# A change to a kernel

A Trainium2 kernel in raw Bass. Each change is traced through the code before it is run; then its result is given, and at the end why.

## The inputs

The reference program's inputs, by name, type and shape:

~~~text
x: float32 [32, 32, 512]
ctx_768: float32 [32, 257, 384]
mask_BxS_bk0: bool [32, 32]
L0_xattn_Wq: float32 [512, 512]
L0_xattn_Wkv: float32 [1024, 384]
L0_attn_Wq: float32 [512, 1024]
L0_attn_bq: float32 [1024]
L0_attn_Wk: float32 [512, 1024]
L0_attn_bk: float32 [1024]
L0_attn_Wv: float32 [512, 1024]
L0_attn_bv: float32 [1024]
L0_attn_Wb: float32 [512, 16]
L0_attn_bb: float32 [16]
L0_attn_Wfd: float32 [512, 16]
L0_attn_bfd: float32 [16]
L0_attn_fast_decay_bias: float32 [16]
L0_attn_Wsd: float32 [512, 16]
L0_attn_bsd: float32 [16]
L0_attn_slow_decay_bias: float32 [16]
L0_attn_Wfg: float32 [512, 16]
L0_attn_bfg: float32 [16]
L0_attn_Wsg: float32 [512, 16]
L0_attn_bsg: float32 [16]
L0_attn_Wg: float32 [512, 1024]
L0_attn_bg: float32 [1024]
L0_attn_onorm_w: float32 [64]
L0_attn_Wo: float32 [1024, 512]
L0_attn_bo: float32 [512]
L0_attn_resonance_flux: float32 []
L0_ffn_router_w: float32 [512, 8]
L0_ffn_gate_proj: float32 [8, 512, 1408]
L0_ffn_up_proj: float32 [8, 512, 1408]
L0_ffn_down_proj: float32 [8, 1408, 512]
~~~

## The kernel

This version passes the check below. Parts that the changes do not touch are left out, as marked.

~~~python
from contextlib import ExitStack
import concourse.bass as bass
from concourse import mybir
F32 = mybir.dt.float32
F32R = mybir.dt.float32r
U8 = mybir.dt.uint8
ALU = mybir.AluOpType
ACT = mybir.ActivationFunctionType
AX = mybir.AxisListType
P = 128
B, N, C = 32, 32, 512
TOK = B * N
NT = TOK // P
# ... lines 14 to 21 left out
HALF = TOK // 2
TH = HALF // P
# ... lines 24 to 26 left out
E, F = 8, 1408
FC = F // P
NG = 5
EPS = 1e-5
class Chain:
    def __init__(self, eng, sem):
        self.eng, self.sem, self.n, self.base = eng, sem, 0, 0
    def link(self, ins):
        self.n += 1
        ins.then_inc(self.sem, 1)
        self.eng.wait_ge(self.sem, self.base + self.n)
def layer_norm(nc, tag, x_nat, xnT, ident, psum, row_scale=None, residual_T=None, before=None, after=None):
    with ExitStack() as ctx:
        sb = lambda name, shape: ctx.enter_context(nc.sbuf_tensor(tag + name, shape, F32))
        sem = lambda name: ctx.enter_context(nc.semaphore(tag + name))
        stats, mv = sb("stats", [P, NT, 6]), sb("mv", [P, NT, 2])
        var, std, rs = sb("var", [P, NT]), sb("std", [P, NT]), sb("rs", [P, NT])
        xn = sb("xn", [P, NT, C])
# ... lines 45 to 47 left out
        with nc.Block() as block:
# ... lines 49 to 57 left out
            def _(dve):
# ... lines 59 to 61 left out
                for t in range(NT):
                    if residual_T is not None:
                        dve.wait_ge(res_ready, t + 1)
                        nc.vector.tensor_tensor(x_nat[:, t, :], x_nat[:, t, :], psum[2 + t % 2], ALU.add).then_inc(added, 1)
                        dve.wait_ge(added, t + 1)
                    ins = nc.vector.bn_stats(stats[:, t, :], x_nat[:, t, :])
                ch.link(ins)
                for t in range(NT):
                    ins = nc.vector.bn_aggr(mv[:, t, :], stats[:, t, :])
                ch.link(ins)
                nc.vector.tensor_scalar(var[:, :], mv[:, :, 1], EPS, None, ALU.add).then_inc(var_ready, 1)
# ... lines 73 to 76 left out
                for t in range(NT):
                    nc.vector.tensor_scalar(xn[:, t, :], x_nat[:, t, :], mv[:, t, 0:1], rs[:, t:t + 1],
                                            ALU.subtract, ALU.mult).then_inc(xn_ready, 1)
            @block.scalar
            def _(act):
                act.wait_ge(var_ready, 1)
                nc.scalar.activation(std[:, :], var[:, :], ACT.Sqrt).then_inc(std_ready, 1)
                for t in range(NT):
                    act.wait_ge(tr_done, t + 1)
                    nc.scalar.copy(xnT[:, :, t * P:(t + 1) * P],
                                   psum[t % 2].rearrange("p (k n) -> p k n", k=KC)).then_inc(copied, 1)
            @block.tensor
            def _(pe):
                if "tensor" in b:
                    b["tensor"](pe)
                if residual_T is not None:
                    for t in range(NT):
# ... lines 94 to 99 left out
                for t in range(NT):
# ... lines 101 to 106 left out
                if after is not None:
                    pe.wait_ge(copied, NT)
                    after(pe)
def cross_attention(nc, d, ps, ident, x_nat, xnT, mask_scale):
    with ExitStack() as ctx:
        sb = lambda name, shape: ctx.enter_context(nc.sbuf_tensor(name, shape, F32))
        sem = lambda name: ctx.enter_context(nc.semaphore(name))
# ... lines 114 to 120 left out
        mask_u8 = ctx.enter_context(nc.sbuf_tensor("mask_u8", [P, NT], U8))
        x_in, w_in, consts, vl_done, vl_copied, vl_out = (sem("x_in"), sem("xw_in"), sem("consts"), sem("vl_done"),
                                                          sem("vl_copied"), sem("vl_out"))
        def load(sp):
            sp.dma_start(x_nat[:, :, :], d["x"].rearrange("(t p) c -> p t c", p=P)).then_inc(x_in, 16)
# ... lines 126 to 132 left out
        def constants(pool):
# ... lines 134 to 136 left out
            nc.gpsimd.affine_select(out=ident[:, :], in_=ident[:, :], compare_op=ALU.not_equal, fill=1.0, base=0,
# ... lines 138 to 154 left out
        layer_norm(nc, "n1_", x_nat, xnT, ident, ps, row_scale=mask_scale[:, :],
# ... lines 156 to 175 left out
        layer_norm(nc, "n2_", x_nat, xnT, ident, ps, residual_T=oT)
def attend(nc, d, ps, ident, wkv, block_mask, qT, oT, vl_out):
    with ExitStack() as ctx:
        sb = lambda name, shape: ctx.enter_context(nc.sbuf_tensor(name, shape, F32))
        sem = lambda name: ctx.enter_context(nc.semaphore(name))
# ... lines 181 to 196 left out
        def batches(eng, step):
            step(0, 0, 0)
            with eng.Fori(0, B // 2 - 1) as i:
# ... lines 200 to 202 left out
        first = lambda b: isinstance(b, int) and b == 0
        with nc.Block() as block:
            @block.sync
            def _(sp):
                def step(b, s):
                    sp.dma_start(ctxT[s][:, :, :], d["ctxT"][bass.ds(b, 1), :, :].rearrange("a (k p) m -> p (a k) m", p=P)
                                 ).then_inc(ctx_in[s], 16)
                    sp.dma_start(v_tail[s][:, :], d["v_last"][bass.ds(b, 1), :]).then_inc(ctx_in[s], 16)
# ... lines 211 to 218 left out
            def _(pe):
                def keys_values(b, s, r):
# ... lines 221 to 228 left out
                    if not (isinstance(b, int) and b < 2):
# ... lines 230 to 241 left out
                def apply(b, s, values_ahead):
# ... lines 243 to 255 left out
                    for c in range(KC):
                        cols = slice(c * P, (c + 1) * P)
                        for m in range(2):
                            pe.matmul(ps[7][:, cols], val[s][:, m, cols], probT[s][:, m, cols], start=(m == 0), stop=False)
                        mm = pe.matmul(ps[7][:, cols], v_tail[s][:, cols], probT_tail[s][:, cols], start=False, stop=True)
# ... lines 261 to 266 left out
                with pe.Fori(0, B // 2 - 1) as i:
# ... lines 268 to 275 left out
            def _(act):
                def step(b, s, r):
                    for c in range(KC):
                        act.wait_ge(k_done, b * KC + c + 1)
                        nc.scalar.copy(kT[s][:, c, :], ps[c][:, 0:M]).then_inc(k_copied, 1)
                    if not (isinstance(b, int) and b < 2):
                        act.wait_ge(o_done, b - 1)
                    for m in range(2):
                        act.wait_ge(v_done, b * 2 + m + 1)
                        nc.scalar.copy(val[s][:, m, :], ps[4 + m]).then_inc(v_copied, 1)
# ... lines 286 to 291 left out
            def _(dve):
                def spread_queries(b, s):
                    if not (isinstance(b, int) and b < 2):
                        dve.wait_ge(s_done, (b - 1) * KC)
                    q = qT[:, :, bass.ds(b * N, N)]
# ... lines 297 to 309 left out
                def take(b, s):
# ... lines 311 to 319 left out
                    nc.vector.tensor_reduce(oT[:, :, bass.ds(b * N, N)], o_masked[:, :, :, :].rearrange("p c h n -> p c n h"),
                                            AX.X, ALU.add).then_inc(o_taken, 1)
# ... lines 322 to 326 left out
                with dve.Fori(0, B // 2 - 1) as i:
# ... lines 328 to 334 left out
def project(nc, d, ps, ident, xnT, v_nat):
    with ExitStack() as ctx:
        sb = lambda name, shape: ctx.enter_context(nc.sbuf_tensor(name, shape, F32))
        sem = lambda name: ctx.enter_context(nc.semaphore(name))
# ... lines 339 to 358 left out
        with nc.Block() as block:
            @block.sync
            def _(sp):
# ... lines 362 to 373 left out
                for t in range(NT):
# ... lines 375 to 383 left out
                for s in range(2):
                    sp.wait_ge(gram_out[s], 16 * NT // 2)
# ... lines 386 to 393 left out
            def tile_cols(t):
                return slice((t % TH) * P, (t % TH + 1) * P)
            @block.tensor
            def _(pe):
                for hf in range(2):
                    cols = slice(hf * HALF, (hf + 1) * HALF)
                    n = hf * JOBS
                    for part in (0, 1, 3, 2):
                        if hf == 0:
                            pe.wait_ge(w_in[part], [64, 16, 16, 16 * (2 * NG + 2)][part])
                        for c in range(HC if part < 3 else 1):
                            if n >= 3:
                                pe.wait_ge(pj_used, n - 2)
                            for k in range(KC):
                                if part < 3:
                                    mm = pe.matmul(ps[PJ_BANK[n % 3]], w[part][:, k, c * P:(c + 1) * P], xnT[:, k, cols],
                                                   start=(k == 0), stop=(k == KC - 1))
                                else:
                                    mm = pe.matmul(ps[PJ_BANK[n % 3]][0:NG * H, :], w_gates[:, k, :], xnT[:, k, cols],
# ... lines 413 to 423 left out
                    for t in range(hf * TH, (hf + 1) * TH):
# ... lines 425 to 447 left out
            def take_pair(eng, copy, a, t, j):
# ... lines 449 to 454 left out
                if j == 6:
                    copy(v_nat[:, t, a * 512:(a + 1) * 512], bank).then_inc(used, 1)
                    return
                for b in range(BT):
# ... lines 459 to 465 left out
                    ins = copy(dst, src)
                ins.then_inc(used, 1)
            @block.vector
            def _(dve):
                dve.wait_ge(w_in[3], 16 * (2 * NG + 2))
                nc.vector.tensor_tensor(g_bias[:, :], g_bias[:, :], g_bias2[:, :], ALU.add).then_inc(bias_done, 1)
                for hf in range(2):
# ... lines 473 to 479 left out
                    for t in range(hf * TH, (hf + 1) * TH):
# ... lines 481 to 483 left out
            def _(act):
                for hf in range(2):
                    cols = slice(hf * HALF, (hf + 1) * HALF)
                    if hf:
                        act.wait_ge(pair_done, hf * TH * PAIRS)
                    n = hf * JOBS
                    for part in (0, 1, 3, 2):
                        for c in range(HC if part < 3 else 1):
                            act.wait_ge(pj_done, n + 1)
                            if part == 3:
                                act.wait_ge(bias_done, 1)
                                nc.scalar.activation(gates[:, cols], ps[PJ_BANK[n % 3]][0:NG * H, :], ACT.Sigmoid,
# ... lines 496 to 501 left out
                    for t in range(hf * TH, (hf + 1) * TH):
                        for j in range(PAIRS):
                            take_pair(act, nc.scalar.copy, 1, t, j)
def recurrence(nc, d, hf):
    with ExitStack() as ctx:
        sb = lambda name, shape: ctx.enter_context(nc.sbuf_tensor(f"{name}_{hf}", shape, F32))
        sem = lambda name: ctx.enter_context(nc.semaphore(f"{name}_{hf}"))
# ... lines 509 to 540 left out
        with nc.Block() as block:
# ... lines 542 to 560 left out
            def _(pool):
# ... lines 562 to 569 left out
                for t in range(N):
# ... lines 571 to 578 left out
                    nc.gpsimd.tensor_tensor(outsum[:, :, 0:m], outs[:, :, 0, 0:m], outs[:, :, 1, 0:m], ALU.add).then_inc(out_done, 1)
# ... lines 580 to 591 left out
            def _(dve):
# ... lines 593 to 599 left out
                ts(rkq[:, :, 0, :], diag(0), 1e-6, None, ALU.add)
                ts(rkq[:, :, 1, :], gt[:, :, NG, :], 1e-6, None, ALU.add).then_inc(sq_ready, 1)
                rf1 = rf[:, 0:1]
                ts(mix[:, 0, 2:3], rf1, 0.0, 1.0, ALU.mult, ALU.add)
                ts(mix[:, 2, 4:5], rf1, 0.0, 1.0, ALU.mult, ALU.add)
# ... lines 605 to 610 left out
                link(ts(mix[:, 1, 3:4], rf1, rf1, 1.0, ALU.mult, ALU.add))
                nc.vector.tensor_copy(mix[:, :, 5:8], mix[:, :, 2:5])
                red(mix[:, :, 8:9], mix[:, :, 2:5], AX.X, ALU.add)
                nc.vector.scalar_tensor_tensor(mix[:, :, 0], mix[:, :, 2], 2.0, mix[:, :, 3], ALU.mult, ALU.add)
                link(nc.vector.scalar_tensor_tensor(mix[:, :, 1], mix[:, :, 4], 2.0, mix[:, :, 3], ALU.mult, ALU.add))
# ... lines 616 to 629 left out
                for i in range(2, 5):
                    for s in range(SG):
                        nc.vector.scalar_tensor_tensor(cf[:, s, :, i], beta[:, s, :], -2.0, kap[:, s, :], ALU.mult, ALU.add)
# ... lines 633 to 640 left out
                for t in range(N):
                    m = 2 * t
                    if t:
# ... lines 644 to 649 left out
                        link(red(pred[:, :, 0:t], prod[:, :, 0:t, 0:m], AX.X, ALU.add))
# ... lines 651 to 656 left out
                        link(red(vp[:, :, 0:t + 1], prod[:, :, 0:t + 1, 0:t], AX.X, ALU.add))
# ... lines 658 to 660 left out
                    if t:
# ... lines 662 to 665 left out
                        link(red(z[:, :, 2:5], dots[:, :, :, 0:t], AX.X, ALU.add))
                    link(tt(zz[:, :, :, :], wz[:, :, t, :, :], bc(z[:, :, None, :], [SG, 3, 9]), ALU.mult))
                    link(red(n2[:, :, :], zz[:, :, :, :], AX.X, ALU.add))
# ... lines 669 to 673 left out
                    nc.vector.scalar_tensor_tensor(psi[u][:, :, 0, 0:w], phi[:, :, 1, 0:w], rf1, phi[:, :, 0, 0:w], ALU.mult, ALU.add)
                    nc.vector.scalar_tensor_tensor(psi[u][:, :, 1, 0:w], phi[:, :, 0, 0:w], rf1, phi[:, :, 1, 0:w], ALU.mult, ALU.add)
# ... lines 676 to 685 left out
def outputs(nc, d, ps, x_nat, xnT, v_nat):
    with ExitStack() as ctx:
        sb = lambda name, shape: ctx.enter_context(nc.sbuf_tensor(name, shape, F32))
        sem = lambda name: ctx.enter_context(nc.semaphore(name))
# ... lines 690 to 700 left out
        ss_done, rms_done, inv_done, normed, y_done, y_used = (sem("ss_done"), sem("rms_done"), sem("oinv_done"), sem("normed"),
                                                               sem("y_done"), sem("y_used"))
        x_bias = sem("x_bias")
        with nc.Block() as block:
            @block.sync
            def _(sp):
# ... lines 707 to 712 left out
                for t in range(NT):
# ... lines 714 to 732 left out
            def _(pe):
# ... lines 734 to 744 left out
                for t in range(NT):
                    s = t % 2
                    pe.wait_ge(t_in[s], 16 * 3 * BT * (t // 2 + 1))
                    if t:
                        pe.wait_ge(y_used, t)
# ... lines 750 to 777 left out
            def _(act):
# ... lines 779 to 784 left out
                for t in range(NT):
                    act.wait_ge(u_done, t + 1)
                    for i in range(BT):
                        nc.scalar.copy(u[:, i, :], ps[i]).then_inc(u_copied, 1)
# ... lines 789 to 803 left out
            def _(dve):
                dve.wait_ge(w_in, 96)
                dve.wait_ge(g_used, 2 * HC)
                for t in range(NT):
                    nc.vector.tensor_tensor(x_nat[:, t, :], x_nat[:, t, :], bo[:, :], ALU.add).then_inc(x_bias, 1)
# ... lines 809 to 818 left out
                    dve.wait_ge(rms_done, 2 * (t + 1))
                    nc.vector.reciprocal(o_rms[:, :, :], o_rms[:, :, :]).then_inc(inv_done, 1)
                    dve.wait_ge(inv_done, t + 1)
                    dve.wait_ge(o_gated, 4 * (t + 1))
                    nc.vector.scalar_tensor_tensor(o_g[:, :, :], o_rms[:, :, :], w_norm[:, 0:1], o_g[:, :, :],
                                                   ALU.mult, ALU.mult).then_inc(normed, 1)
                    dve.wait_ge(y_done, t + 1)
                    dve.wait_ge(x_bias, t + 1)
                    nc.vector.tensor_tensor(x_nat[:, t, :], x_nat[:, t, :], ps[2], ALU.add).then_inc(y_used, 1)
def delta_rule(nc, d, ps, ident, x_nat, xnT):
    with nc.sbuf_tensor("v_nat", [P, NT, H * DK], F32) as v_nat:
        project(nc, d, ps, ident, xnT, v_nat)
        for hf in range(2):
            recurrence(nc, d, hf)
        outputs(nc, d, ps, x_nat, xnT, v_nat)
    layer_norm(nc, "n3_", x_nat, xnT, ident, ps)
SCRATCH = {"v_last": (B, C), "gram": (TOK, H * 3 * N), "gates": ((NG + 1) * H, TOK),
           "coef": (B * H, N * 2 * N), "outw": (B * H, 2 * N * N)}
def route(nc, d, ps, xnT, weight):
    with ExitStack() as ctx:
        sb = lambda name, shape: ctx.enter_context(nc.sbuf_tensor(name, shape, F32))
        sem = lambda name: ctx.enter_context(nc.semaphore(name))
        router = sb("router", [P, KC, E])
        order = sb("order", [P, E])
        s, best, at_best, first = sb("s", [P, NT, E]), sb("best", [P, NT]), sb("at_best", [P, NT, E]), sb("first", [P, NT])
        top, chosen, left, e = sb("top", [P, NT, E]), sb("chosen", [P, NT, E]), sb("left", [P, NT, E]), sb("expd", [P, NT, E])
        total = sb("r_total", [P, NT])
        w_in, consts, scored, own, shifted, exp_done = sem("rt_in"), sem("rt_consts"), sem("scored"), sem("rt_own"), sem("shifted"), sem("rt_exp")
        wide = lambda ap: ap[:, :, None].to_broadcast([P, NT, E])
        with nc.Block() as block:
            @block.sync
            def _(sp):
                sp.dma_start(router[:, :, :], d["router_w"].rearrange("(k p) e -> p k e", p=P)).then_inc(w_in, 16)
            @block.gpsimd
            def _(pool):
                for x in range(E):
                    nc.gpsimd.memset(order[:, x:x + 1], float(E - x)).then_inc(consts, 1)
            @block.tensor
            def _(pe):
                pe.wait_ge(w_in, 16)
                for t in range(NT):
                    for k in range(KC):
                        mm = pe.matmul(ps[0][:, t * E:(t + 1) * E], xnT[:, k, t * P:(t + 1) * P], router[:, k, :],
                                       start=(k == 0), stop=(k == KC - 1))
                mm.then_inc(scored, 1)
            @block.scalar
            def _(act):
                act.wait_ge(shifted, 1)
                nc.scalar.activation(e[:, :, :], e[:, :, :], ACT.Exp).then_inc(exp_done, 1)
            @block.vector
            def _(dve):
                link = Chain(dve, own).link
                tt, red = nc.vector.tensor_tensor, nc.vector.tensor_reduce
                dve.wait_ge(scored, 1)
                dve.wait_ge(consts, E)
                link(nc.vector.tensor_copy(s[:, :, :], ps[0][:, 0:NT * E].rearrange("p (t e) -> p t e", e=E)))
                link(nc.vector.tensor_copy(left[:, :, :], s[:, :, :]))
                for rank in range(2):
                    link(red(best[:, :], left[:, :, :], AX.X, ALU.max))
                    if rank == 0:
                        tt(e[:, :, :], s[:, :, :], wide(best), ALU.subtract).then_inc(shifted, 1)
                    link(tt(at_best[:, :, :], left[:, :, :], wide(best), ALU.is_equal))
                    link(tt(at_best[:, :, :], at_best[:, :, :], order[:, None, :].to_broadcast([P, NT, E]), ALU.mult))
                    link(red(first[:, :], at_best[:, :, :], AX.X, ALU.max))
                    link(tt(top[:, :, :], at_best[:, :, :], wide(first), ALU.is_equal))
                    if rank == 0:
                        link(nc.vector.tensor_copy(chosen[:, :, :], top[:, :, :]))
                        link(nc.vector.scalar_tensor_tensor(left[:, :, :], top[:, :, :], -3e38, left[:, :, :], ALU.mult, ALU.add))
                    else:
                        link(tt(chosen[:, :, :], chosen[:, :, :], top[:, :, :], ALU.add))
                dve.wait_ge(exp_done, 1)
                link(tt(e[:, :, :], e[:, :, :], chosen[:, :, :], ALU.mult))
                link(red(total[:, :], e[:, :, :], AX.X, ALU.add))
                link(nc.vector.reciprocal(total[:, :], total[:, :]))
                link(tt(weight[:, :, :], e[:, :, :], wide(total), ALU.mult))
def experts(nc, d, ps, ident, x_nat, xnT, out):
    with ExitStack() as ctx:
        sb = lambda name, shape, dt=F32: ctx.enter_context(nc.sbuf_tensor(name, shape, dt))
        sem = lambda name: ctx.enter_context(nc.semaphore(name))
        weight = sb("weight", [P, NT, E])
# ... lines 899 to 906 stand in the diff
        h_lo = [sb(f"h_lo{s}", [P, HALF], F32R) for s in range(2)]
        raw_in = [sem(f"raw_in{s}") for s in range(2)]
        xh_done, xl_done, wh_done, wl_done = sem("xh_done"), sem("xl_done"), sem("wh_done"), sem("wl_done")
        gate_done, up_done, silu_done, hid_done, hh_done, hl_done, down_done, y_used, stored = (
            sem("gate_done"), sem("up_done"), sem("silu_done"), sem("hid_done"), sem("hh_done"), sem("hl_done"),
            sem("down_done"), sem("ey_used"), sem("stored"))
        STEPS = 2 * FC
        with nc.Block() as block:
            @block.sync
            def _(sp):
                for g in range(E * STEPS):
                    e, f, s = g // STEPS, g % FC, g % 2
                    if g >= 2:
                        sp.wait_ge(wl_done, g - 1)
                        sp.wait_ge(wh_done, g - 1)
                    cols = slice(f * P, (f + 1) * P)
                    for n, src in enumerate(("gate_proj", "up_proj")):
                        sp.dma_start(raw[s][:, n, :].rearrange("p (k f) -> p k f", k=KC),
                                     d[src][e][:, cols].rearrange("(k p) f -> p k f", p=P)).then_inc(raw_in[s], 16)
                    sp.dma_start(raw[s][:, 2, :], d["down_proj"][e][cols, :]).then_inc(raw_in[s], 16)
                sp.wait_ge(y_used, E * NT + TH)
                sp.dma_start(out.rearrange("b n c -> (b n) c").rearrange("(t p) c -> p t c", p=P), x_nat[:, :, :]).then_inc(stored, 16)
                sp.wait_ge(stored, 16)
            @block.tensor
            def _(pe):
                def gate_up(base, n):
                    hf, u = n // FC, n % 2
                    pe.wait_ge(silu_done, base + n + 1)
                    pe.wait_ge(hid_done, base + n + 1)
                    pe.wait_ge(wh_done, base + n + 1)
# ... lines 937 to 943 stand in the diff
                            mm = pe.matmul(bank, lo, xh, start=False, stop=(k == KC - 1))
                        mm.then_inc(done, 1)
                def down(base, e, n):
                    hf, f, u = n // FC, n % FC, n % 2
                    pe.wait_ge(hh_done, base + n + 1)
                    pe.wait_ge(hl_done, base + n + 1)
                    for j in range(TH):
# ... lines 951 to 959 stand in the diff
                with pe.Fori(0, E) as e:
                    base = e * STEPS
                    gate_up(base, 0)
                    for n in range(STEPS):
                        if n + 1 < STEPS:
                            gate_up(base, n + 1)
                        down(base, e, n)
# ... lines 967 to 977 stand in the diff
                    nc.scalar.activation(silu[u][:, :], ps[u], ACT.Silu).then_inc(silu_done, 1)
# ... lines 979 to 1004 stand in the diff
                    dve.wait_ge(up_done, base + n + 1)
                    dve.wait_ge(silu_done, base + n + 3)
                    if not (isinstance(base, int) and base + n < 2):
                        dve.wait_ge(down_done, (base + n - 1) * TH)
                    nc.vector.tensor_tensor(hid[u][:, :], silu[u][:, :], ps[2 + u], ALU.mult).then_inc(hid_done, 1)
                    dve.wait_ge(hh_done, base + n + 1)
                    nc.vector.tensor_tensor(h_lo[u][:, :], hid[u][:, :], h_hi[u][:, :].bitcast(F32), ALU.subtract).then_inc(hl_done, 1)
                def add(base, e, hf):
                    for j in range(TH):
                        t = hf * TH + j
                        dve.wait_ge(down_done, (base + (hf + 1) * FC - 1) * TH + j + 1)
                        nc.vector.scalar_tensor_tensor(x_nat[:, t, :], ps[4 + j], weight[:, t, bass.ds(e, 1)], x_nat[:, t, :],
                                                       ALU.mult, ALU.add).then_inc(y_used, 1)
                def expert(base, e, last):
                    for n in range(STEPS):
                        hidden(base, n)
# ... lines 1021 to 1027 stand in the diff
                for k in range(KC):
                    dve.wait_ge(xh_done, k + 1)
                    nc.vector.tensor_tensor(x_lo[:, k, :], xnT[:, k, :], x_hi[:, k, :].bitcast(F32), ALU.subtract).then_inc(xl_done, 1)
                split_weights(0, 0)
                split_weights(1, 1)
                expert(0, 0, False)
                with dve.Fori(1, E - 1) as e:
                    expert(e * STEPS, e, False)
                expert((E - 1) * STEPS, E - 1, True)
def perceiver_layer(nc, d, out):
    with ExitStack() as ctx:
        sb = lambda name, shape: ctx.enter_context(nc.sbuf_tensor(name, shape, F32))
        ps = [ctx.enter_context(nc.psum_tensor(f"bank{i}", [P, 512], F32))[:, :] for i in range(8)]
        ident = sb("ident", [P, P])
        x_nat = sb("x_nat", [P, NT, C])
        xnT = sb("xnT", [P, KC, TOK])
        mask_scale = sb("mask_scale", [P, NT])
        cross_attention(nc, d, ps, ident, x_nat, xnT, mask_scale)
        delta_rule(nc, d, ps, ident, x_nat, xnT)
        experts(nc, d, ps, ident, x_nat, xnT, out)
def kernel(**inputs):
    import numpy as np
    import concourse.bacc as bacc
    from concourse.bass_utils import run_bass_kernel_spmd as run
    a = {k: np.asarray(v) for k, v in inputs.items()}
    lay = np.ascontiguousarray
    arrays = {
        "x": lay(a["x"].reshape(TOK, C)),
        "mask": lay(a["mask_BxS_bk0"].reshape(NT, P).T),
        "ctxT": lay(a["ctx_768"].transpose(0, 2, 1)),
        "ctx_last": lay(a["ctx_768"][:, M - 1, :].T),
        "wqT": lay(a["L0_xattn_Wq"].T),
        "wkvT": lay(a["L0_xattn_Wkv"].T),
    }
    for name in ("Wq", "Wk", "Wv", "Wg", "Wo", "Wb", "Wfd", "Wsd", "Wfg", "Wsg"):
        arrays[name] = lay(a["L0_attn_" + name])
    for name in ("bq", "bk", "bv", "bg"):
        arrays[name] = lay(a["L0_attn_" + name].reshape(HC, P).T)
    for name in ("bb", "bfd", "bsd", "bfg", "bsg", "fast_decay_bias", "slow_decay_bias", "onorm_w"):
        arrays[name] = lay(a["L0_attn_" + name].reshape(-1, 1))
    arrays["bo"] = lay(a["L0_attn_bo"].reshape(1, C))
    arrays["rf"] = lay(a["L0_attn_resonance_flux"].reshape(1, 1))
    for name in ("router_w", "gate_proj", "up_proj", "down_proj"):
        arrays[name] = lay(a["L0_ffn_" + name])
    nc = bacc.Bacc("TRN2", target_bir_lowering=False, num_devices=1)
    d = {k: nc.dram_tensor("in_" + k, v.shape, mybir.dt.from_np(v.dtype), kind="ExternalInput").ap()
         for k, v in arrays.items()}
    for name, shape in SCRATCH.items():
        d[name] = nc.dram_tensor("scratch_" + name, shape, F32, kind="Internal").ap()
    out = nc.dram_tensor("out", (B, N, C), F32, kind="ExternalOutput").ap()
    perceiver_layer(nc, d, out)
    r = run(nc, [{"in_" + k: v for k, v in arrays.items()}], core_ids=[0])
    return r.results[0]["out"]
~~~

## The check

Each version is built for the chip and then run in the instruction-level simulator with its race detector on. The run must end, and the outputs must be finite and agree with the reference within bounds. A version can fail by a data race, a semaphore race, a deadlock, NaN or inf, wrong values, a read of memory that it has not written, or a refusal by the build. The simulator fills memory that was never written with NaN and refuses most reads of bytes that still belong to an earlier tile.

## Change 1, to the kernel above

~~~diff
--- before.py
+++ after.py
@@ -899,8 +899,8 @@
         route(nc, d, ps, xnT, weight)
         x_hi, x_lo = sb("x_hi", [P, KC, TOK], F32R), sb("x_lo", [P, KC, TOK], F32R)
         raw = [sb(f"w_raw{s}", [P, 3, 512]) for s in range(2)]
-        w_hi = [sb(f"w_hi{s}", [P, 3, 512], F32R) for s in range(2)]
-        w_lo = [sb(f"w_lo{s}", [P, 3, 512], F32R) for s in range(2)]
+        w_hi = [sb(f"w_hi{s}", [P, 3, 512], F32R) for s in range(4)]
+        w_lo = [sb(f"w_lo{s}", [P, 3, 512], F32R) for s in range(4)]
         silu = [sb(f"silu{s}", [P, HALF]) for s in range(2)]
         hid = [sb(f"hid{s}", [P, HALF]) for s in range(2)]
         h_hi = [sb(f"h_hi{s}", [P, HALF], F32R) for s in range(2)]
@@ -937,7 +937,7 @@
                     pe.wait_ge(wl_done, base + n + 1)
                     for w, bank, done in ((0, ps[u], gate_done), (1, ps[2 + u], up_done)):
                         for k in range(KC):
-                            hi, lo = w_hi[u][:, w, k * P:(k + 1) * P], w_lo[u][:, w, k * P:(k + 1) * P]
+                            hi, lo = w_hi[n % 4][:, w, k * P:(k + 1) * P], w_lo[n % 4][:, w, k * P:(k + 1) * P]
                             xh, xl = (x[:, k, hf * HALF:(hf + 1) * HALF] for x in (x_hi, x_lo))
                             pe.matmul(bank, hi, xh, start=(k == 0), stop=False)
                             pe.matmul(bank, hi, xl, start=False, stop=False)
@@ -951,9 +951,9 @@
                         if f == 0:
                             pe.wait_ge(y_used, e * NT + hf * TH + j + 1)
                         cols = slice(j * P, (j + 1) * P)
-                        pe.matmul(ps[4 + j], h_hi[u][:, cols], w_hi[u][:, 2, :], start=(f == 0), stop=False)
-                        pe.matmul(ps[4 + j], h_hi[u][:, cols], w_lo[u][:, 2, :], start=False, stop=False)
-                        pe.matmul(ps[4 + j], h_lo[u][:, cols], w_hi[u][:, 2, :], start=False,
+                        pe.matmul(ps[4 + j], h_hi[u][:, cols], w_hi[n % 4][:, 2, :], start=(f == 0), stop=False)
+                        pe.matmul(ps[4 + j], h_hi[u][:, cols], w_lo[n % 4][:, 2, :], start=False, stop=False)
+                        pe.matmul(ps[4 + j], h_lo[u][:, cols], w_hi[n % 4][:, 2, :], start=False,
                                   stop=(f == FC - 1)).then_inc(down_done, 1)
                 pe.wait_ge(xh_done, KC)
                 pe.wait_ge(xl_done, KC)
@@ -967,11 +967,12 @@
             @block.scalar
             def _(act):
                 def split_weights(g, u, r):
-                    act.wait_ge(raw_in[u], (r + 1) * 48)
-                    if not (isinstance(g, int) and g < 2):
-                        act.wait_ge(down_done, (g - 1) * TH)
-                    nc.scalar.copy(w_hi[u][:, :, :], raw[u][:, :, :]).then_inc(wh_done, 1)
-                def hidden(g, u, ahead, r):
+                    act.wait_ge(raw_in[u % 2], (r + 1) * 48)
+                    if not (isinstance(g, int) and g < 4):
+                        act.wait_ge(down_done, (g - 3) * TH)
+                    nc.scalar.copy(w_hi[u][:, :, :], raw[u % 2][:, :, :]).then_inc(wh_done, 1)
+                def hidden(g, v, ahead, r):
+                    u = v % 2
                     act.wait_ge(gate_done, g + 1)
                     if not (isinstance(g, int) and g < 2):
                         act.wait_ge(hid_done, g + 1)
@@ -979,26 +980,26 @@
                     act.wait_ge(hid_done, g + 3)
                     nc.scalar.copy(h_hi[u][:, :], hid[u][:, :]).then_inc(hh_done, 1)
                     if ahead:
-                        split_weights(g + 2, u, r + 1)
+                        split_weights(g + 2, (v + 2) % 4, r + 1)
                 act.sem_inc(silu_done, 2)
                 for k in range(KC):
                     nc.scalar.copy(x_hi[:, k, :], xnT[:, k, :]).then_inc(xh_done, 1)
                 split_weights(0, 0, 0)
                 split_weights(1, 1, 0)
-                hidden(0, 0, True, 0)
-                hidden(1, 1, True, 0)
-                with act.Fori(1, E * STEPS // 2 - 1) as i:
-                    for u in range(2):
-                        hidden(i * 2 + u, u, True, i)
-                for u in range(2):
-                    hidden(E * STEPS - 2 + u, u, False, 0)
+                for v in range(4):
+                    hidden(v, v, True, v // 2)
+                with act.Fori(1, E * STEPS // 4 - 1) as i:
+                    for v in range(4):
+                        hidden(i * 4 + v, v, True, i * 2 + v // 2)
+                for v in range(4):
+                    hidden(E * STEPS - 4 + v, v, v < 2, E * STEPS // 2 - 2 + v // 2)
             @block.vector
             def _(dve):
                 def split_weights(g, u):
                     dve.wait_ge(wh_done, g + 1)
-                    if not (isinstance(g, int) and g < 2):
-                        dve.wait_ge(down_done, (g - 1) * TH)
-                    nc.vector.tensor_tensor(w_lo[u][:, :, :], raw[u][:, :, :], w_hi[u][:, :, :].bitcast(F32),
+                    if not (isinstance(g, int) and g < 4):
+                        dve.wait_ge(down_done, (g - 3) * TH)
+                    nc.vector.tensor_tensor(w_lo[u][:, :, :], raw[u % 2][:, :, :], w_hi[u][:, :, :].bitcast(F32),
                                             ALU.subtract).then_inc(wl_done, 1)
                 def hidden(base, n):
                     u = n % 2
@@ -1021,7 +1022,7 @@
                         if n == FC:
                             add(base, e, 0)
                         if not (last and n >= STEPS - 2):
-                            split_weights(base + n + 2, n % 2)
+                            split_weights(base + n + 2, (n + 2) % 4)
                     add(base, e, 1)
                 dve.sem_inc(hid_done, 2)
                 dve.sem_inc(y_used, TH)
~~~

### Trace

1. Hunks in order.
- Allocation: `w_hi` and `w_lo` go from two to four buffers each.
- `gate_up`: PE reads slot `n % 4` instead of `u`, weights 0 and 1.
- `down`: PE reads slot `n % 4`, weight 2, for banks 4 to 7.
- ACT `split_weights`: `raw[u % 2]`, `w_hi[u]`, with the `down_done` wait loosened from `(g - 1) * TH` to `(g - 3) * TH`. ACT `hidden` takes `v`, with `u = v % 2`.
- ACT driver: split target `(v + 2) % 4`, and a loop of four steps per trip.
- DVE `split_weights`: the same looser wait, and `raw[u % 2]`.
- DVE `expert`: slot `(n + 2) % 4`.

2. Space. TOK = 1024, HALF = 512, NT = 8, TH = 4, FC = 11, STEPS = 22, KC = 4. Bytes per partition: `x_nat` and `xnT` 32 KiB, `x_hi` and `x_lo` 32, `raw` 12, the eight weight buffers 48, `silu`, `hid`, `h_hi` and `h_lo` 16. With small tensors the total is near 141 KiB, against about 208 KiB usable. It fits.

3. ACT trip counts. The prologue runs g = 0..3. `Fori(1, 43)` gives i = 1..42, so g = 4..171. The tail runs g = 172..175, and splits ahead only for v = 0, 1, which are g = 174 and 175. All 176 steps are covered, and ACT's split of step g always lands in slot g % 4: 4i + v + 2 modulo 4 is `(v + 2) % 4`.

4. `raw_in` targets. Step g is use g // 2 of its raw buffer and needs (g // 2 + 1) * 48. For g = 2, r = 0 + 1 and the target is 96. In the loop, r + 1 = 2i + v//2 + 1 = (g + 2) // 2. In the tail, step 174 gets r = 87, and 174 // 2 = 87. SP refills a buffer only after `wl_done` and `wh_done` reach g - 1, meaning both splits of step g - 2 are done. Counts agree.

5. Does the looser wait expose `h_hi`? Previously ACT's split also held it back to down of earlier steps. Now ACT writes `h_hi[u]` for g after `act.wait_ge(hid_done, g + 3)`. With the initial increment of 2, that means DVE has written hid of step g, and DVE first did `dve.wait_ge(down_done, (base + n - 1) * TH)`, so down of step g - 2 is complete. `h_lo` follows that same wait on DVE. For PSUM, `gate_up` waits for silu and hid of step g - 2. These reuses remain closed.

6. Expert 0, slots. PE reads n % 4 with g = n. DVE uses `(n + 2) % 4` for g = n + 2, and ACT uses g % 4. All agree. ACT's overwrite for g = 4 waits `down_done` >= 4, so down(0) has released slot 0. At g = 20, slot 0, the wait is 68, covering down(16). Nothing is wrong within this expert.

7. Do the slots still agree when n restarts at 0? STEPS = 22, and 22 % 4 = 2. ACT counts globally, while PE and DVE count inside an expert.
- g = 22 (e = 1, n = 0): ACT writes `w_hi[2]`. DVE does this split at n = 20 of expert 0, slot 22 % 4 = 2. PE then reads `w_hi[0]` and `w_lo[0]`, which still hold step 20.
- g = 23: the splits fill slot 3, PE reads slot 1.
- g = 24 (n = 2): ACT writes `w_hi[0]`. DVE at n = 0 writes `w_lo[2]` and subtracts `w_hi[2]`, which holds step 22, from the raw weights of step 24. PE reads slot 2.

With two buffers the restart did no harm because 22 is even. With four buffers every odd expert is shifted by two.

8. Are these misplaced accesses at least ordered? Take ACT's write of `w_hi[0]` for step 24, issued inside ACT `hidden(22)`. Its waits are `raw_in[0]`, `down_done` >= (24 - 3) * 4 = 84, and, earlier in the same body, `gate_done` >= 23 and `hid_done` >= 25. The value 84 covers down of steps 0..20 only. The hid wait implies `up_done` 23, so PE's gate and up reads of slot 0 for step 22 are finished.

9. The remaining reader of slot 0 is down at n = 0 of expert 1, g = 22: `pe.matmul(ps[4 + j], h_hi[u][:, cols], w_hi[n % 4][:, 2, :], ...)`. It waits `hh_done` >= 23 and `hl_done` >= 23, and the `y_used` count. `hh_done` 23 comes from ACT's h_hi copy directly before the write in question. `hl_done` 23 comes from DVE after that. PE has already run `gate_up` for g = 23, which waited `wh_done` >= 24, but the write for 24 is the one that raises `wh_done` to 25. Thus PE does not wait for that write, and ACT's wait of 84 does not wait for down(22), which would raise `down_done` from 84 + 4 to 92.

10. Could another route order them? SP's refill for g = 24 needs only `wl_done` and `wh_done` at 23, so it is early. The DVE wait in hid of step 22 is `down_done` (22 - 1) * 4 = 84, again too low. The TensorE reads weight 2 of `w_hi[0]` while ACT writes all of `w_hi[0]`, with no edge in either direction. The same pattern recurs with down(23) in slot 1 against the write of step 25, and with down(24) in slot 2 against the write of step 26, whose wait is 92.

11. Hang check. PE's `wh_done` and `wl_done` counts are in global steps and unchanged, and all increments still occur. The looser waits ask for less than before. No cycle appears, and `add` still waits on `down_done` per expert half.

12. Weighing. The values computed from expert 1 on would be wrong, because PE multiplies by another step's weights. That appears only when the output is compared at the end. Before that, in the first step of expert 1, the unordered ACT write and PE read of `w_hi[0]` occur on every schedule, with the race detector on. The forecast is a failure by a data race on the weight buffers, with wrong values behind it.

Verdict before the run: it fails with a data race (chance of passing: 2 in 100).

### Result

The version failed with a data race.

~~~text
RaceCondition: Single-core race (core 0)
READ(w_hi0) without proper synchronization with prior op WRITE(w_hi0) which is Activation instruction #835, but this READ is only synchronized with Activation instructions through #834.
Prior Instruction I-10040 : ACT TensorCopy wait:S[down_done]>=R[Activation_tmp_10037] out=[dt.float32r@w_hi0_set:[[1536, 128], [1, 1536]]] in=[dt.float32@w_raw0_set:[[1536, 128], [1, 1536]]]  update:S[wh_done]++1
Current Instruction I-9014 :  PE Matmult wait:S[ey_used]>=R[PE_tmp_9011] out=[dt.float32@bank4_set:[[512, 128], [1, 512]]] in=[dt.float32r@w_hi0_set+1024:[[1536, 128], [1, 512]], dt.float32r@h_hi0_set:[[512, 128], [1, 128]]] start_tensor_calc=True stop_tensor_calc=False tile_size=(128, 128) tile_position=(0, 0) 
~~~

## Trying a fix

Steps 7 to 9 found it: I-9014 is the bank4 matmul of `down` behind the `ey_used` wait, at n = 0 of an odd expert. It reads `w_hi0`, which ACT's I-10040 fills two steps ahead. PE and DVE must add 2 to the slot in odd experts.

~~~diff
--- before.py
+++ after.py
@@ -930,5 +930,5 @@
             @block.tensor
             def _(pe):
-                def gate_up(base, n):
+                def gate_up(base, n, q):
                     hf, u = n // FC, n % 2
                     pe.wait_ge(silu_done, base + n + 1)
@@ -938,5 +938,5 @@
                     for w, bank, done in ((0, ps[u], gate_done), (1, ps[2 + u], up_done)):
                         for k in range(KC):
-                            hi, lo = w_hi[n % 4][:, w, k * P:(k + 1) * P], w_lo[n % 4][:, w, k * P:(k + 1) * P]
+                            hi, lo = w_hi[(n + q) % 4][:, w, k * P:(k + 1) * P], w_lo[(n + q) % 4][:, w, k * P:(k + 1) * P]
                             xh, xl = (x[:, k, hf * HALF:(hf + 1) * HALF] for x in (x_hi, x_lo))
                             pe.matmul(bank, hi, xh, start=(k == 0), stop=False)
@@ -944,5 +944,5 @@
                             mm = pe.matmul(bank, lo, xh, start=False, stop=(k == KC - 1))
                         mm.then_inc(done, 1)
-                def down(base, e, n):
+                def down(base, e, n, q):
                     hf, f, u = n // FC, n % FC, n % 2
                     pe.wait_ge(hh_done, base + n + 1)
@@ -952,17 +952,19 @@
                             pe.wait_ge(y_used, e * NT + hf * TH + j + 1)
                         cols = slice(j * P, (j + 1) * P)
-                        pe.matmul(ps[4 + j], h_hi[u][:, cols], w_hi[n % 4][:, 2, :], start=(f == 0), stop=False)
-                        pe.matmul(ps[4 + j], h_hi[u][:, cols], w_lo[n % 4][:, 2, :], start=False, stop=False)
-                        pe.matmul(ps[4 + j], h_lo[u][:, cols], w_hi[n % 4][:, 2, :], start=False,
+                        pe.matmul(ps[4 + j], h_hi[u][:, cols], w_hi[(n + q) % 4][:, 2, :], start=(f == 0), stop=False)
+                        pe.matmul(ps[4 + j], h_hi[u][:, cols], w_lo[(n + q) % 4][:, 2, :], start=False, stop=False)
+                        pe.matmul(ps[4 + j], h_lo[u][:, cols], w_hi[(n + q) % 4][:, 2, :], start=False,
                                   stop=(f == FC - 1)).then_inc(down_done, 1)
                 pe.wait_ge(xh_done, KC)
                 pe.wait_ge(xl_done, KC)
-                with pe.Fori(0, E) as e:
-                    base = e * STEPS
-                    gate_up(base, 0)
-                    for n in range(STEPS):
-                        if n + 1 < STEPS:
-                            gate_up(base, n + 1)
-                        down(base, e, n)
+                with pe.Fori(0, E // 2) as i:
+                    for v in range(2):
+                        e = i * 2 + v
+                        base = e * STEPS
+                        gate_up(base, 0, 2 * v)
+                        for n in range(STEPS):
+                            if n + 1 < STEPS:
+                                gate_up(base, n + 1, 2 * v)
+                            down(base, e, n, 2 * v)
             @block.scalar
             def _(act):
@@ -1017,5 +1019,5 @@
                         nc.vector.scalar_tensor_tensor(x_nat[:, t, :], ps[4 + j], weight[:, t, bass.ds(e, 1)], x_nat[:, t, :],
                                                        ALU.mult, ALU.add).then_inc(y_used, 1)
-                def expert(base, e, last):
+                def expert(base, e, last, q):
                     for n in range(STEPS):
                         hidden(base, n)
@@ -1023,5 +1025,5 @@
                             add(base, e, 0)
                         if not (last and n >= STEPS - 2):
-                            split_weights(base + n + 2, (n + 2) % 4)
+                            split_weights(base + n + 2, (n + 2 + q) % 4)
                     add(base, e, 1)
                 dve.sem_inc(hid_done, 2)
@@ -1032,8 +1034,10 @@
                 split_weights(0, 0)
                 split_weights(1, 1)
-                expert(0, 0, False)
-                with dve.Fori(1, E - 1) as e:
-                    expert(e * STEPS, e, False)
-                expert((E - 1) * STEPS, E - 1, True)
+                expert(0, 0, False, 0)
+                with dve.Fori(0, E // 2 - 1) as i:
+                    for v in (1, 2):
+                        e = i * 2 + v
+                        expert(e * STEPS, e, False, 2 * (v % 2))
+                expert((E - 1) * STEPS, E - 1, True, 2)
 def perceiver_layer(nc, d, out):
     with ExitStack() as ctx:
~~~

Slots on PE and DVE now equal the global step modulo 4, as on ACT, so the wait for `(g - 3) * TH` covers `down` of step g - 4, the slot's last reader. PE runs four pairs; DVE runs expert 0, three pairs for 1 to 6, then 7. Counts, targets and space stay unchanged. The remaining risk is the longer unrolled loop bodies and the expert index `i * 2 + v` in `bass.ds`; both forms resemble existing code. Chance of passing: 90 in 100.

The patched version passed the check.

The run confirms that with `q` on PE and DVE all 176 steps use one slot per global step, and that the loosened `(g - 3) * TH` wait is then enough. The patch cures the fault. It adds no wait and keeps the four buffers and ACT's lead; it gives up only the shorter loop bodies. No hunk was tested alone, and the patched version was not run on a chip.

## Why change 1 failed

Each step's ring slot has to be the same on every engine: the reader must find that step's data there, and a reuse wait protects only the reader that the slot number implies. Here the slots part when n restarts, since 22 % 4 = 2.

Before the change the wait for step 24 was (24 - 1) * 4 = 92, which includes down(22), and 22 % 2 = 0 kept the slots equal.

A chip would be harmed: engines run independently unless a semaphore orders them, as the Trainium skill's architecture page states, and PE would use another step's weights in any case (not run).

The trace in hindsight. The forecast was right. Step 7 decided it, by restarting n at 0 after 22 steps against four slots; steps 8 to 10 then found the pair and showed that the wait of 84 stops at down(20). These steps hold. The result settles the race of step 9. The wrong weights and the mixed `w_lo` of step 7 follow from the code but were never compared in the failing version; the patched version has neither, since the offset of 2 in odd experts gives PE and DVE the slot of the global step. No deciding step rested on left-out lines.

To carry over. When a ring of buffers grows, check on every engine that each loop whose counter restarts has a length that is a multiple of the new slot count, or carries the offset over, before trusting the data in a slot or a reuse wait loosened to match the deeper ring.
